# A change to a kernel

A Trainium2 kernel in Tile. Each change is traced through the code before it is run; then its result is given, and at the end why.

## The inputs

From the reference program:

~~~python
kernel_name = 'mk_conv_preact_d4_conv_nhwc128_e787d1'
~~~

The reference program's inputs, by name, type and shape:

~~~text
x: float32 [2, 128, 128, 128]
L0_conv_Wq: float32 [128, 128]
L0_conv_bq: float32 [128]
L0_conv_Wk: float32 [128, 128]
L0_conv_bk: float32 [128]
L0_conv_Wv: float32 [128, 128]
L0_conv_bv: float32 [128]
L0_conv_Wp: float32 [128, 128]
L0_conv_bp: float32 [128]
L0_conv_bias_table: float32 [2209, 4]
L1_conv_w1: float32 [128, 128, 16, 2]
L1_conv_w2: float32 [128, 128, 16, 2]
L1_conv_ff_w0: float32 [128, 512]
L1_conv_ff_b0: float32 [512]
L1_conv_ff_w1: float32 [512, 128]
L1_conv_ff_b1: float32 [128]
L1_conv_ln_g: float32 [128]
L1_conv_ln_b: float32 [128]
L2_conv_Wf: float32 [128, 128]
L2_conv_bf: float32 [128]
L2_conv_Wi: float32 [128, 128]
L2_conv_bi: float32 [128]
L2_conv_Wd: float32 [128, 128]
L2_conv_bd: float32 [128]
L2_conv_A_real: float32 [64, 7, 7]
L2_conv_A_imag: float32 [64, 7, 7]
L2_conv_B_real: float32 [64, 7, 7]
L2_conv_B_imag: float32 [64, 7, 7]
L3_conv_W_in: float32 [512, 128]
L3_conv_conv_w: float32 [256, 1, 3, 3]
L3_conv_conv_b: float32 [256]
L3_conv_x_proj_w: float32 [4, 40, 256]
L3_conv_dt_proj_w: float32 [4, 256, 8]
L3_conv_dt_proj_b: float32 [4, 256]
L3_conv_A_logs: float32 [1024, 16]
L3_conv_Ds: float32 [1024]
L3_conv_ln_w: float32 [256]
L3_conv_ln_b: float32 [256]
L3_conv_W_out: float32 [128, 256]
~~~

## The kernel

This version passes the check below. Parts that the changes do not touch are left out, as marked.

~~~python
import math
from contextlib import ExitStack, contextmanager
import numpy as np
import concourse.bass as bass
import concourse.tile as tile
from concourse import mybir
F32 = mybir.dt.float32
AF = mybir.ActivationFunctionType
ALU = mybir.AluOpType
PSUM = bass.MemoryType.PSUM
DRAM = bass.MemoryType.DRAM
P = 128
NB = 2
C = 128
HW = 128
# ... lines 16 to 20 left out
class Consts:
    def __init__(self, ctx, tc, ins):
        nc = tc.nc
        pool = ctx.enter_context(tc.tile_pool(name="consts", bufs=1))
        self.ident = pool.tile([P, P], F32, name="ident")
        nc.sync.dma_start(self.ident, ins["c_ident"])
# ... lines 27 to 32 left out
def rsqrt_of(nc, out, in_, eps, mhalf):
    nc.gpsimd.tensor_scalar(out, in_, eps, None, ALU.add)
    nc.gpsimd.tensor_tensor(out, out, mhalf, ALU.pow)
def group_affine(tc, cs, small, psum, stats, scale, shift, tag, ps_tag="gn_ps"):
# ... lines 37 to 44 left out
    nc.vector.tensor_tensor(dev, mv[:, 0:1], mean, ALU.subtract)
    var = small.tile([P, 1], F32, name=f"gn_var_{tag}", tag="gn_var")
    nc.vector.scalar_tensor_tensor(var, dev, dev, mv[:, 1:2], ALU.mult, ALU.add)
# ... lines 48 to 51 left out
    rsqrt_of(nc, scale, gvar, 1e-5, cs.mhalf[:, 0:1])
    nc.vector.tensor_scalar(shift, mean, scale, -1.0, ALU.mult, ALU.mult)
def halves_affine(tc, cs, small, psum, stats, scale, shift, tag):
# ... lines 55 to 59 left out
    nc.vector.tensor_tensor(low, cs.group[:, 0:half], cs.group[:, half:P], ALU.add)
# ... lines 61 to 65 left out
    def grouped(a, name):
        ps = psum.tile([P, 512], F32, name=f"hn_{name}_ps_{tag}", tag=f"hn_{name}_ps")
        nc.tensor.matmul(ps[:, 0:2], mat, a, start=True, stop=True)
        out = small.tile([P, 2], F32, name=f"hn_{name}_{tag}", tag=f"hn_{name}")
        nc.vector.tensor_copy(out, ps[:, 0:2])
# ... lines 71 to 78 left out
    nc.vector.tensor_tensor(dev, mv[:, :, 0], mean, ALU.subtract)
    nc.vector.tensor_tensor(dev, dev, dev, ALU.mult)
    nc.vector.tensor_tensor(dev, dev, mv[:, :, 1], ALU.add)
    var = merged(grouped(dev, "var"), "var")
    mean = merged(mean, "mean")
    rsqrt_of(nc, scale, var, 1e-5, cs.mhalf[:, 0:1])
    nc.vector.tensor_scalar(shift, mean, scale, -1.0, ALU.mult, ALU.mult)
@contextmanager
def in_order(tc):
# ... lines 88 to 94 left out
    last = {}
    for i in traced[start:]:
        prev = last.get(i.engine)
# ... lines 98 to 103 left out
        last[i.engine] = i
def layer0(tc, cs, ins, x, x1, stats1):
    nc = tc.nc
    NH, HD, WS, HS = 4, 32, 16, 8
# ... lines 108 to 110 left out
    with ExitStack() as ctx:
# ... lines 112 to 128 left out
        bias = w.tile([P, 2, NH, 1024], F32, name="relbias")
        tab = ins["table_rev"]
        for qt in range(2):
            for h in range(NH):
                for r in range(4):
# ... lines 134 to 140 left out
                    nc.scalar.dma_start(
                        bias[p0 : p0 + 32, qt, h, :].rearrange("p (a b) -> p a b", b=32), src
# ... lines 143 to 150 left out
        nc.vector.tensor_tensor(rowb, rowps[:, 0:P], bprow, ALU.add)
# ... lines 152 to 161 left out
        def stats_group(b, blk, g, ps, tag):
            xl = stats[b, blk]
            tps = ps.tile([P, 4, P], F32, name=f"xt_{b}_{blk}_{g}", tag=tag)
            for j in range(4):
                nc.tensor.transpose(tps[:, j, :], xl[:, 4 * g + j, :], cs.ident)
            nc.vector.bn_stats(stats[b][:, blk * 2 + g, :], tps.rearrange("p a b -> p (a b)"))
# ... lines 168 to 182 left out
        def strip_group(b, k, half, g, ps, tag):
            xl, flip = xs_[b, k, half]
            sc, sh = affine[b]
            tps = ps.tile([P, 4, P], F32, name=f"xq_{b}_{k}_{half}_{g}", tag=tag)
            for j in range(4):
                r = 4 * g + j
                nc.tensor.transpose(tps[:, j, :], xl[:, 7 - r if flip else r, :], cs.ident)
            r = 8 * half + 4 * g
            nc.vector.tensor_scalar(
                xs_[b, k][:, r : r + 4, HS : HS + HW], tps, sc, sh, ALU.mult, ALU.add
# ... lines 193 to 197 left out
        def keys(b, k, j):
# ... lines 199 to 206 left out
            nc.vector.tensor_scalar(
                kc[b, k].rearrange("p a b -> p (a b)")[:, cols], kps[:, 0:384],
                bcol["k"], None, ALU.add,
# ... lines 210 to 219 left out
        held = {}
        def residual(m):
# ... lines 222 to 229 left out
            nc.gpsimd.tensor_tensor(
                xres, xres, rowb.unsqueeze(1).to_broadcast([P, 2, C]), ALU.add
# ... lines 232 to 243 left out
        def queries(m):
# ... lines 245 to 255 left out
            nc.vector.tensor_scalar(
                turned(qT), qps[:, 0:256].rearrange("p (a q) -> p a q", q=P),
                bcol["q"], qscale, ALU.add, ALU.mult,
# ... lines 259 to 288 left out
        def biased(u, g, h):
# ... lines 290 to 297 left out
            nc.vector.tensor_tensor_reduce(
                v["s", qt][:, h, cols], v["sps", qt, g][h], bias[:, qt, h, cols],
                op0=ALU.add, op1=ALU.min, scale=-1.0, scalar=3.0e38,
                accum_out=v["nm", qt][:, g, h : h + 1],
            )
        def exponentials(u):
# ... lines 304 to 307 left out
            for h in range(NH):
                nc.scalar.activation(
                    s[:, h, :], s[:, h, :], AF.Exp, bias=nm[:, 2, h : h + 1], scale=-1.0,
                    accum_out=v["sums"][:, qt, h : h + 1],
                )
        def turn(u, c):
# ... lines 314 to 319 left out
            for j in range(4):
                k0 = (4 * g + j) * P
                nc.tensor.transpose(tps[:, j, :], v["s", qt][:, h, k0 : k0 + P], cs.ident)
# ... lines 323 to 351 left out
        def spread(m):
            v = held[m]
            rps = ps_m.tile([P, 512], F32, name=f"rps_{m}", tag="misc")
            for qt in range(2):
                nc.tensor.matmul(
                    rps[:, qt * P : (qt + 1) * P], v["recx"][:, qt, :], cs.ident,
# ... lines 358 to 370 left out
        def project(m):
# ... lines 372 to 381 left out
            nc.vector.tensor_tensor(
                xo, pps[:, 0:256].rearrange("p (a c) -> p a c", c=C), v["xres"], ALU.add
# ... lines 384 to 389 left out
        def measure(m):
            b, wh, ww = wins[m]
            v = held.pop(m)
            xps = ps_m.tile([P, 512], F32, name=f"xps_{m}", tag="misc")
            for qt in range(2):
                nc.tensor.transpose(xps[:, qt * P : (qt + 1) * P], v["xo"][:, qt, :], cs.ident)
            nc.vector.bn_stats(stats1[b][:, wh * NW + ww, :], xps[:, 0:256])
# ... lines 397 to 436 left out
        slots = 2 * len(wins)
        with in_order(tc):
# ... lines 439 to 450 left out
            for u in range(-1, slots + 3):
# ... lines 452 to 496 left out
                if second:
                    spread(m)
# ... lines 499 to 504 left out
                if first:
                    measure(m - 1)
                if live:
                    background(u)
def layer1(tc, cs, ins, x1, x2, stats1, stats2):
    nc = tc.nc
    NM, NCOMP, HID = 16, 32, 512
    with ExitStack() as ctx:
# ... lines 513 to 542 left out
        for b in range(NB):
            gts = []
            with tc.tile_pool(name=f"l1_x_{b}", bufs=3) as xpool, \
                 tc.tile_pool(name=f"l1_f_{b}", bufs=2) as fpool, \
                 tc.tile_pool(name=f"l1_psa_{b}", bufs=2, space=PSUM) as psa:
                for d in range(2):
                    f = fpool.tile([P, 48, HW], F32, name=f"f_{b}_{d}", tag="f")
                    for blk in range(8):
# ... lines 551 to 556 left out
                        for g in range(2):
# ... lines 558 to 562 left out
                            n1 = n0 + 8 * g
                            nc.scalar.activation(
                                f[:, :, n1 : n1 + 8].rearrange("c k n -> c n k"), fps,
                                AF.Copy, scale=sc[:, b : b + 1],
                            )
                    nc.vector.tensor_scalar(f[:, 0, :], f[:, 0, :], sh0[:, b : b + 1], None, ALU.add)
# ... lines 569 to 581 left out
                    for g in range(8):
                        tps = psa.tile([P, 4, P], F32, name=f"gtp_{b}_{d}_{g}", tag="gtps")
                        for j in range(4):
                            n0 = 4 * (4 * g + j)
                            nc.tensor.transpose(
                                tps[:, j, :], gm[:, n0 : n0 + 4, :].rearrange("o n k -> o (n k)"), cs.ident
# ... lines 588 to 593 left out
            with tc.tile_pool(name=f"l1_acc_{b}", bufs=1) as accp, \
# ... lines 595 to 598 left out
                for d in (1, 0):
                    for g in range(32):
# ... lines 601 to 608 left out
                        else:
                            part = acc[:, 4 * g : 4 * g + 4, :]
                            nc.vector.tensor_tensor(part, part, ips, ALU.add)
                for tb in range(32):
                    t = f"{b}_{tb}"
                    xr = mp.tile([P, 4, C], F32, name=f"xr1_{t}", tag="xr1")
                    nc.sync.dma_start(xr, x1[b, 4 * tb : 4 * tb + 4].rearrange("r w c -> w r c"))
                    h1 = mp.tile([P, 4, 512], F32, name=f"h1_{t}", tag="h1")
                    src = acc[:, 4 * tb : 4 * tb + 4, :].rearrange("o h w -> o (h w)")
                    for j in range(4):
                        hps = psb.tile([P, 512], F32, name=f"hps_{t}_{j}", tag="hps")
                        nc.tensor.matmul(hps, fw0[:, j * P : (j + 1) * P], src, start=True, stop=True)
                        nc.scalar.activation(h1[:, j, :], hps, AF.Relu, bias=fb0[:, j : j + 1])
# ... lines 622 to 630 left out
                    nc.vector.tensor_tensor(h2, ops, wide(rows["ff_b1"]), ALU.add)
                    st = mp.tile([P, 4, 6], F32, name=f"st1_{t}", tag="st1")
                    mv = mp.tile([P, 4, 2], F32, name=f"mv1_{t}", tag="mv1")
                    for r in range(4):
                        nc.vector.bn_stats(st[:, r, :], h2[:, r, :])
# ... lines 636 to 638 left out
                    for r in range(4):
                        nc.vector.tensor_scalar(
                            h2[:, r, :], h2[:, r, :], mv[:, r, 0:1], rstd[:, r : r + 1],
                            ALU.subtract, ALU.mult,
                        )
                    nc.gpsimd.tensor_tensor(xr, xr, wide(rows["ln_b"]), ALU.add)
                    nc.vector.tensor_tensor(h2, h2, wide(rows["ln_g"]), ALU.mult)
                    xo = mp.tile([P, 4, C], F32, name=f"xo1_{t}", tag="xo1")
                    nc.vector.tensor_tensor(xo, h2, xr, ALU.add)
                    xps = psc.tile([P, 4, P], F32, name=f"xps1_{t}", tag="xps1")
                    for r in range(4):
                        nc.tensor.transpose(xps[:, r, :], xo[:, r, :], cs.ident)
                    xps = xps.rearrange("p a b -> p (a b)")
                    nc.vector.bn_stats(stats2[b][:, tb, :], xps)
                    xT = mp.tile([P, 512], F32, name=f"xT1_{t}", tag="xT1")
                    nc.scalar.copy(xT, xps)
                    nc.sync.dma_start(x2[b, :, 512 * tb : 512 * tb + 512], xT)
def layer2(tc, cs, ins, x2, x3, stats2, stats3):
    nc = tc.nc
    HC = C // 2
    N = 512
    STEPS = HW * HW // (2 * N)
    with ExitStack() as ctx:
# ... lines 662 to 674 left out
        one_col = w.tile([P, 1], F32, name="one_col")
        nc.gpsimd.memset(one_col, 1.0)
        eps_col = w.tile([P, 1], F32, name="eps_col")
        nc.gpsimd.memset(eps_col, 1e-8)
        minus = w.tile([P, P], F32, name="minus")
        nc.vector.tensor_scalar(minus, cs.ident, -1.0, None, ALU.mult)
# ... lines 681 to 692 left out
        bias = w.tile([P, NB, 3, 2], F32, name="bias")
        with tc.tile_pool(name="l2_gn_ps", bufs=1, space=PSUM) as gps:
            for b in range(NB):
# ... lines 696 to 699 left out
                for r in range(2):
                    cols = slice(r * HC, (r + 1) * HC)
                    for p0 in (0, HC):
                        nc.tensor.matmul(
                            aps[p0 : p0 + HC, r, :], cs.ident[:, cols], st, start=True, stop=True
# ... lines 705 to 708 left out
                                start=True, stop=True,
                            )
                nc.vector.tensor_copy(aff[:, :, b, :], aps)
                nc.vector.tensor_tensor(bias[:, b], bcol, bps, ALU.add)
                nc.vector.tensor_scalar(bias[:, b, 0], bias[:, b, 0], 2.0, None, ALU.add)
                nc.vector.tensor_scalar(wg[:, b], wcat, st[:, 0:1], None, ALU.mult)
        ps_g = pool("l2_ps_g", 2, space=PSUM)
        ps_a = pool("l2_ps_a", 1, space=PSUM)
        ps_s = pool("l2_ps_s", 1, space=PSUM)
        halves = ((0, 0), (HC, 1))
        held = {}
        V, A = nc.vector, nc.scalar
        def over(a, n=NB):
            return a.unsqueeze(1).to_broadcast([P, n, N])
        def pairs(a):
            return a.unsqueeze(1).to_broadcast([P, 2, NB, N])
        def both(a):
            return a.unsqueeze(1).unsqueeze(1).to_broadcast([P, 2, NB, N])
        def tile_of(i, name, shape, pl=one, tag=None):
            held.setdefault(i, {})[name] = t = pl.tile(shape, F32, name=f"{name}_{i}", tag=tag or f"l2{name}")
            return t
        D, W, H = [P, 2, NB, N], [P, NB, N], [P, N]
        def load(i):
            xT = tile_of(i, "xT", [P, NB, 2 * N], two)
            p0 = 2 * N * i
            for b in range(NB):
                nc.sync.dma_start(xT[:, b, :], x2[b, :, p0 : p0 + 2 * N])
            tab = tile_of(i, "tab", [P, 2 * N])
            nc.sync.dma_start(tab, ins["c_fft"][:, p0 : p0 + 2 * N])
        def load_halves(i):
            xh = tile_of(i, "xh", D, two)
            for q, h in halves:
                p0 = 2 * N * i + N * h
                for r in range(2):
                    nc.sync.dma_start(
                        xh[q : q + HC, r],
# ... lines 745 to 751 stand in the diff
                    nc.sync.dma_start(
                        x3[:, r * HC : (r + 1) * HC, p0 : p0 + N].rearrange("b c n -> c b n"),
                        xh[q : q + HC, r],
                    )
        def kernels(i, j, name):
            ps = tile_of(i, name, [P, 2, N], ps_a, "l2aps")
            for r in range(2):
                for q, h in halves:
                    nc.tensor.matmul(
                        ps[q : q + HC, r, :], ker[:, j, r, :], held[i]["tab"][:, h * N : (h + 1) * N],
                        start=True, stop=True,
                    )
            return ps
        def gate(i, j, r):
            ps = tile_of(i, f"g{j}{r}", W, ps_g, "l2gps")
            for b in range(NB):
                for q, h in halves:
                    nc.tensor.matmul(
                        ps[q : q + HC, b, :], wg[:, b, j, r * HC : (r + 1) * HC],
                        held[i]["xT"][:, b, h * N : (h + 1) * N], start=True, stop=True,
                    )
        def gated(i, j, r, out, func):
            for b in range(NB):
                A.activation(out[:, r, b], held[i][f"g{j}{r}"][:, b], func, bias=bias[:, b, j, r : r + 1])
        def front(i):
            h = lambda n: held[i][n]
            def a1():
                ps = kernels(i, 0, "aps")
                A.activation(tile_of(i, "sq", [P, 2, N]), ps, AF.Square)
            def a2():
                V.tensor_tensor(tile_of(i, "mag", H), h("sq")[:, 0], h("sq")[:, 1], ALU.add)
            def a3():
                A.activation(h("mag"), h("mag"), AF.Sqrt, bias=eps_col)
            def a4():
                V.tensor_scalar(tile_of(i, "rec", H), h("mag"), 1e-8, None, ALU.add)
            def a5():
                V.reciprocal(h("rec"), h("rec"))
            def a6():
                A.activation(h("mag"), h("mag"), AF.Sigmoid)
            def a7():
                V.scalar_tensor_tensor(h("rec"), h("mag"), 0.95, h("rec"), ALU.mult, ALU.mult)
            def a8():
                V.tensor_tensor(tile_of(i, "ar", [P, 2, N], two), h("aps"), over(h("rec"), 2), ALU.mult)
            def a9():
                A.activation(tile_of(i, "sq", [P, 2, N]), h("ar"), AF.Square)
            def a10():
                V.tensor_tensor(tile_of(i, "al", H, two), h("sq")[:, 0], h("sq")[:, 1], ALU.add)
                kernels(i, 1, "bps")
            def a11():
                A.copy(tile_of(i, "br", [P, 2, N]), h("bps"))
            def f1(r):
                if r == 0:
                    tile_of(i, "f", D, two)
                gated(i, 0, r, h("f"), AF.Sigmoid)
            def i1(r):
                if r == 0:
                    tile_of(i, "ig", D)
                gated(i, 1, r, h("ig"), AF.Sigmoid)
            def d1(r):
                if r == 0:
                    tile_of(i, "e", D)
                gated(i, 2, r, h("e"), AF.Abs)
            def d2(r):
# ... lines 815 to 839 stand in the diff
                        scale=aff[:, r, b, 0:1], bias=aff[:, r, b, 1:2],
                    )
            def v1():
                V.tensor_tensor(tile_of(i, "v", D, two), h("xn"), both(h("br")[:, 0]), ALU.mult)
            def v2():
                V.tensor_tensor(h("xn"), h("xn"), both(h("br")[:, 1]), ALU.mult)
            def v3():
                V.tensor_tensor(h("v")[:, 0], h("v")[:, 0], h("xn")[:, 1], ALU.subtract)
            def v4():
                V.tensor_tensor(h("v")[:, 1], h("v")[:, 1], h("xn")[:, 0], ALU.add)
            def v5():
                V.tensor_tensor(h("v"), h("v"), h("ig"), ALU.mult)
# ... lines 852 to 861 stand in the diff
            f, x = v["f"], v["v"]
            ar, ai = v["ar"][:, 0], v["ar"][:, 1]
            t, d, u, t2, S, p, q, b = (
                tile_of(i, n, W) for n in ("t", "d", "u", "t2", "S", "p", "q", "b")
            )
            m1 = tile_of(i, "m1", D)
            m2 = tile_of(i, "m2", D, tag="l2s")
            hv = tile_of(i, "hv", D, tag="l2ln")
            tt, stt = V.tensor_tensor, V.scalar_tensor_tensor
            sq = lambda o, a: A.activation(o, a, AF.Square)
            M, AD, SU = ALU.mult, ALU.add, ALU.subtract
            def last(r):
                ps = tile_of(i, f"xs{r}", W, ps_s, "l2sps")
                for n in range(NB):
                    nc.tensor.matmul(ps[:, n], cs.ident, v["xh"][:, r, n], start=True, stop=False)
# ... lines 877 to 905 stand in the diff
                lambda: tt(b, S, q, AD),
                lambda: tt(q, q, d, M),
                lambda: tt(q, q, t2, SU),
                lambda: tt(t, d, b, M),
# ... lines 910 to 917 stand in the diff
            load_halves(0)
            for i in range(-1, STEPS):
                if i + 2 < STEPS and i >= 0:
                    load(i + 2)
                elif i < 0:
                    load(1)
                    load_halves(1)
                ahead = front(i + 1) if i + 1 < STEPS else []
                behind = back(i) if i >= 0 else []
                n = max(len(behind), 1)
                for j in range(n):
                    if behind:
# ... lines 930 to 939 stand in the diff
    VEC = (3, 4, 5, 6, 7, 8)
    with ExitStack() as ctx:
        pool = lambda name, bufs, **kw: ctx.enter_context(tc.tile_pool(name=name, bufs=bufs, **kw))
        w = pool("l3a_w", 1)
        two = pool("l3a_two", 2)
        three = pool("l3a_three", 3)
        ps_t = pool("l3a_ps_t", 2, space=PSUM)
        ps_z = pool("l3a_ps_z", 2, space=PSUM)
        ps_c = pool("l3a_ps_c", 2, space=PSUM)
        win = w.tile([P, 256], F32, name="win")
        nc.sync.dma_start(win, ins["winT"][:, 0:256])
        cw = w.tile([P, len(MAT), 256], F32, name="cw")
        nc.sync.dma_start(cw.rearrange("p t e -> p (t e)"), rows_of(ins["conv_w_t"], len(MAT) * 256))
        cv = w.tile([P, 9, 2], F32, name="cv")
        nc.sync.dma_start(cv.rearrange("p t e -> p (t e)"), cols_of(ins["conv_w_t"], 9 * 256))
        cb = w.tile([P, 2], F32, name="cb")
        nc.sync.dma_start(cb, cols_of(ins["L3_conv_conv_b"], 256))
        nc.vector.tensor_tensor(
            cw, cw, win.unsqueeze(1).to_broadcast([P, len(MAT), 256]), ALU.mult
        )
        for b in range(NB):
            for hg in range(4):
                xpad = two.tile([P, 34, 130], F32, name=f"xpad_{b}_{hg}", tag="xpad")
                nc.gpsimd.memset(xpad[:, :, 0:1], 0.0)
                nc.gpsimd.memset(xpad[:, :, 129:130], 0.0)
                if hg == 0:
                    nc.gpsimd.memset(xpad[:, 0:1, 1:129], 0.0)
                if hg == 3:
                    nc.gpsimd.memset(xpad[:, 33:34, 1:129], 0.0)
                r = max(32 * hg - 1, 0)
                end = min(32 * hg + 33, HW)
                while r < end:
                    n = min(8, end - r)
                    xl = two.tile([P, 8, HW], F32, name=f"x3l_{b}_{hg}_{r}", tag="x3l")
                    nc.sync.dma_start(
                        xl[:, 0:n, :].rearrange("c r w -> c (r w)"), x3[b, :, r * HW : (r + n) * HW]
                    )
                    p0 = r - 32 * hg + 1
                    nc.scalar.activation(
                        xpad[:, p0 : p0 + n, 1:129], xl[:, 0:n, :], AF.Identity,
                        bias=sh[:, b : b + 1], scale=sc[:, b : b + 1],
# ... lines 981 to 983 left out
                for e in range(2):
# ... lines 985 to 999 left out
                    for g in range(4):
# ... lines 1001 to 1011 left out
                        for i, tap in enumerate(VEC):
                            dy, dx = tap // 3, tap % 3
                            r = 8 * g + dy
                            nc.vector.scalar_tensor_tensor(
                                acc, xz[:, r : r + 8, dx : dx + HW], cv[:, tap, e : e + 1],
                                cps if i == 0 else acc, ALU.mult, ALU.add,
                            )
                        nc.scalar.activation(
                            xwe[:, :, 8 * g : 8 * g + 8, :].rearrange("p g r w -> p r g w"),
                            acc.rearrange("p r (g w) -> p r g w", w=32),
                            AF.Silu, bias=cb[:, e : e + 1],
                        )
                for wg in range(4):
                    t = f"{b}_{hg}_{wg}"
                    xv = two.tile([P, 2, 32, 32], F32, name=f"xv_{t}", tag="xv")
                    for e in range(2):
                        nc.gpsimd.tensor_copy(xv[:, e], xw[e][:, wg].rearrange("p h w -> p w h"))
                        nc.sync.dma_start(
                            xs[0, b, hg, wg, :, e, :], xw[e][:, wg].rearrange("p h w -> p (h w)")
                        )
                        nc.sync.dma_start(
                            xs[1, b, hg, wg, :, e, :], xv[:, e].rearrange("p w h -> p (w h)")
                        )
                    xt = two.tile([P, 8, 256], F32, name=f"xt_{t}", tag="xt")
                    for g in range(4):
                        tps = ps_t.tile([P, 2, 2, P], F32, name=f"xtps_{t}_{g}", tag="x3t")
                        for j in range(2):
                            for e in range(2):
                                h0 = 4 * (2 * g + j)
                                nc.tensor.transpose(
                                    tps[:, j, e, :],
                                    xw[e][:, wg, h0 : h0 + 4, :].rearrange("p h w -> p (h w)"),
                                    cs.ident,
# ... lines 1045 to 1049 left out
def layer3_scan(tc, cs, ins, xs, xst, ys):
    nc = tc.nc
    NS, DR, NX, T = 16, 8, 40, 512
    with ExitStack() as ctx:
# ... lines 1054 to 1064 left out
        tc.keep_in_program_order(
            nc.scalar.preload_act_table_set("natural_log_exp_and_others")
# ... lines 1067 to 1082 left out
        nc.vector.tensor_tensor(dsk[:, 0], dsk[:, 0], dsk[:, 1], ALU.add)
        na = w.tile([P, 4, 32], F32, name="na")
        nc.sync.dma_start(na, ins["A_logs_t"])
        nc.scalar.activation(na, na, AF.Exp)
# ... lines 1087 to 1096 left out
        held = {}
# ... lines 1098 to 1102 left out
        def load_x(i):
# ... lines 1104 to 1106 left out
            nc.sync.dma_start(xc, xs[k % 2, b, hg, wg, :, :, sub * T : sub * T + T])
# ... lines 1108 to 1125 left out
            def f(i):
                k = parts[i][1]
                v = held[i]
                if e == 0:
                    v["xps"] = ps_m.tile([P, T], F32, name=f"xdps_{tag_of(i)}", tag="misc")
                nc.tensor.matmul(
                    v["xps"][0:NX, :], xpw[:, k, e, :], v["xc"][:, e, :],
                    start=(e == 0), stop=(e == 1),
                )
# ... lines 1135 to 1140 left out
            nc.sync.dma_start(v["cd"], xd[DR + NS : NX, :])
            v["xd"] = xd
        def turn_b(i):
            v = held[i]
            v["bps"] = ps_m.tile([P, 4, NX], F32, name=f"btps_{tag_of(i)}", tag="misc")
            for j in range(4):
                nc.tensor.transpose(
                    v["bps"][:, j, :], v["xd"][0:NX, j * P : (j + 1) * P], cs.ident[0:NX, 0:NX]
                )
        def turned_b(i):
            v = held[i]
            v["bt"] = two.tile([P, 4, NX], F32, name=f"bt_{tag_of(i)}", tag="bt")
            nc.vector.tensor_copy(v["bt"], v["bps"])
        def ranks(e):
            def f(i):
                k = parts[i][1]
                v = held[i]
                ps = ps_m.tile([P, T], F32, name=f"dtps_{tag_of(i)}_{e}", tag="misc")
                nc.tensor.matmul(
                    ps, dtw[:, k, e * P : (e + 1) * P], v["xd"], start=True, stop=True
                )
                v.setdefault("dps", []).append(ps)
            return f
        def softplus_a(i):
            v = held[i]
            ae = one.tile([P, 2, T], F32, name=f"ae_{tag_of(i)}", tag="ae")
            for e in range(2):
                nc.scalar.activation(ae[:, e, :], v["dps"][e], AF.Abs)
            nc.scalar.activation(ae, ae, AF.Exp, scale=-1.0)
            v["ae"] = ae
        def softplus_b(i):
            v = held[i]
            up = one.tile([P, 2, T], F32, name=f"up_{tag_of(i)}", tag="up")
            nc.vector.tensor_scalar(up, v["ae"], 1.0, None, ALU.add)
            v["up"] = up
        def softplus_c(i):
            v = held[i]
# ... lines 1178 to 1197 stand in the diff
            for n in range(4):
                src = bass.AP(dd.tensor, dd.offset, [[T, 32], [32 * T, 8], [1, T]])
                nc.sync.dma_start(db[32 * n : 32 * n + 32], src)
            cb = two.tile([P, 4, T], F32, name=f"cb_{t}", tag="cb")
            cd = v["cd"]
            for n in range(4):
                src = bass.AP(cd.tensor, cd.offset + n * T, [[0, 32], [4 * T, 4], [1, T]])
                nc.sync.dma_start(cb[32 * n : 32 * n + 32], src)
            v["db"], v["cb"] = db, cb
        def turn(g):
            def f(i):
                v = held[i]
                tps = ps_m.tile([P, 2, 2, P], F32, name=f"dltps_{tag_of(i)}_{g}", tag="misc")
                for j in range(2):
                    for e in range(2):
                        p0 = (2 * g + j) * P
                        nc.tensor.transpose(tps[:, j, e, :], v["dl"][:, e, p0 : p0 + P], cs.ident)
                v.setdefault("tps", []).append(tps)
            return f
        def turned(g):
            def f(i):
                v = held[i]
                if g == 0:
                    v["du"] = two.tile([P, 4, 256], F32, name=f"du_{tag_of(i)}", tag="du")
                nc.vector.tensor_tensor(
                    v["du"][:, 2 * g : 2 * g + 2, :], v["ut"][:, 2 * g : 2 * g + 2, :],
                    v["tps"][g].rearrange("p j e d -> p j (e d)"), ALU.mult,
                )
            return f
        def skip(e):
            def f(i):
                k = parts[i][1]
                v = held[i]
                if e == 0:
                    v["ysb"] = one.tile([P, 2, T], F32, name=f"ysb_{tag_of(i)}", tag="ysb")
                ysb, yps = v["ysb"], v["yps"]
                if k < 2:
                    nc.vector.scalar_tensor_tensor(
                        ysb[:, e, :], v["xc"][:, e, :], dsk[:, 0, k, e : e + 1], yps[e],
                        ALU.mult, ALU.add,
                    )
                else:
                    nc.vector.tensor_copy(ysb[:, e, :], yps[e])
            return f
        def unturn(g):
            def f(i):
                v = held[i]
                tps = ps_m.tile([P, 2, 2, P], F32, name=f"ytps_{tag_of(i)}_{g}", tag="misc")
                for j in range(2):
                    for e in range(2):
                        p0 = (2 * g + j) * P
                        nc.tensor.transpose(tps[:, j, e, :], v["ysb"][:, e, p0 : p0 + P], cs.ident)
                v.setdefault("ytps", []).append(tps)
            return f
        def store(i):
            b, k, s, sub = parts[i]
            v = held.pop(i)
            yt = one.tile([P, 4, 256], F32, name=f"yt_{tag_of(i)}", tag="yt")
            for g in range(2):
                nc.scalar.copy(
                    yt[:, 2 * g : 2 * g + 2, :], v["ytps"][g].rearrange("p j e d -> p j (e d)")
                )
            i0 = 8 * s + 4 * sub
            if k % 2 == 0:
                dst = ys[b, k].rearrange("(i j) d -> j i d", j=P)[:, i0 : i0 + 4, :]
            else:
                dst = ys[b, k].rearrange("(j i) d -> j i d", i=P)[:, i0 : i0 + 4, :]
            nc.sync.dma_start(dst, yt)
        steps = [
            (-15, "end", load_x), (-10, "end", load_u),
# ... lines 1268 to 1275 stand in the diff
        ]
        def at(g, place):
            for r, where, step in steps:
                i, rest = divmod(g - r, 8)
                if where == place and rest == 0 and 0 <= i < len(parts):
                    step(i)
        def exponentials(g):
            i, s = divmod(g, 8)
            q, e = divmod(s, 2)
            k = parts[i][1]
            da = three.tile([P, 4, T], F32, name=f"da_{tag_of(i)}_{s}", tag="da")
            for j in range(4):
                c = 8 * q + 4 * e + j
                nc.scalar.activation(
                    da[:, j, :], held[i]["db"][:, 4 * e + j, :], AF.Exp, scale=na[:, k, c : c + 1]
                )
            held[i][("da", s)] = da
        def products(g):
            i, s = divmod(g, 8)
            q, half = divmod(s, 2)
            v = held[i]
            but = five.tile([P, 2, 8, 4, 32], F32, name=f"but_{tag_of(i)}_{s}", tag="but")
            v[("but", q, half)] = but
            bt = v["bt"]
            du = v["du"].rearrange("p t (g c) -> p t g c", c=32)
            for j in range(2):
# ... lines 1302 to 1308 stand in the diff
                        )
                    else:
                        nc.scalar.activation(
                            but[:, j, :, n, :], du[:, tb], AF.Copy, scale=bt[:, tb, c : c + 1]
                        )
        def sums(g):
            i, s = divmod(g, 8)
            q, e = divmod(s, 2)
            v = held[i]
            if q == 0:
                v.setdefault("yps", {})[e] = ps_y.tile(
                    [P, T], F32, name=f"yps_{tag_of(i)}_{e}", tag=f"yps{e}"
                )
            hs = v.pop(("hs", s))
            for j in range(4):
                nc.tensor.matmul(
                    v["yps"][e][32 * j : 32 * j + 32, :], sel, hs[:, j, :],
                    start=(q == 0), stop=(q == 3),
                )
        def tiles(g):
            i, s = divmod(g, 8)
            q, e = divmod(s, 2)
            b, k, _, _ = parts[i]
            rev = k >= 2
            v = held[i]
            if (b, k) not in states:
                states[(b, k)] = two.tile([P, 32], F32, name=f"state_{b}_{k}", tag="state")
                nc.gpsimd.memset(states[(b, k)], 0.0)
            state = states[(b, k)]
            da = v.pop(("da", s))
            hs = three.tile([P, 4, T], F32, name=f"hs_{tag_of(i)}_{s}", tag="hs")
            c0 = 8 * q + 4 * e
            for j in range(4):
                ups = ps_u.tile([P, T], F32, name=f"ups_{tag_of(i)}_{s}_{j}", tag="ups")
                for tb in range(4):
                    nc.tensor.transpose(
                        ups[:, tb * P : (tb + 1) * P],
                        v[("but", q, tb // 2)][:, tb % 2, 4 * e + j].rearrange("p n c -> p (n c)"),
                        cs.ident,
# ... lines 1348 to 1351 left out
                nc.vector.tensor_tensor_scan(
                    o, a, u, state[:, c0 + j : c0 + j + 1], ALU.mult, ALU.add
# ... lines 1354 to 1356 left out
        def kept(g):
# ... lines 1358 to 1360 left out
            last = hs[:, :, 0:1] if k >= 2 else hs[:, :, T - 1 : T]
            nc.scalar.copy(states[(b, k)][:, 4 * s : 4 * s + 4].unsqueeze(2), last)
# ... lines 1363 to 1369 left out
        slots = 8 * len(parts)
        with in_order(tc):
            for g in range(-15, slots + 7):
# ... lines 1373 to 1377 left out
                at(g, "mid")
# ... lines 1379 to 1389 left out
                at(g, "end")
def layer3_out(tc, cs, ins, x3, ys, out, sc, sh):
    nc = tc.nc
    D = 256
    with ExitStack() as ctx:
# ... lines 1395 to 1397 left out
        ps = pool("l3c_ps", 2, space=PSUM)
        wz = w.tile([P, D], F32, name="wz")
# ... lines 1400 to 1402 left out
        lnw = w.tile([P, D], F32, name="lnw")
        nc.sync.dma_start(lnw, rows_of(ins["L3_conv_ln_w"], D))
        lnb = w.tile([P, D], F32, name="lnb")
        nc.sync.dma_start(lnb, rows_of(ins["L3_conv_ln_b"], D))
        wide = lambda a: a.unsqueeze(1).to_broadcast([P, 4, D])
        for b in range(NB):
            for it in range(32):
# ... lines 1410 to 1413 left out
                yl = two.tile([P, 4, 4, D], F32, name=f"yl_{t}", tag="yl")
# ... lines 1415 to 1419 left out
                nc.scalar.activation(
                    xT, xl, AF.Identity, bias=sh[:, b : b + 1], scale=sc[:, b : b + 1]
                )
                z = two.tile([P, 4, D], F32, name=f"z_{t}", tag="z")
                for g in range(2):
                    zps = ps.tile([P, 2, D], F32, name=f"zps_{t}_{g}", tag="zps")
# ... lines 1426 to 1428 left out
                y = two.tile([P, 4, D], F32, name=f"y_{t}", tag="y")
                nc.gpsimd.tensor_tensor(yl[:, 0], yl[:, 0], yl[:, 2], ALU.add)
                nc.vector.tensor_tensor(y, yl[:, 1], yl[:, 3], ALU.add)
                nc.vector.tensor_tensor(y, y, yl[:, 0], ALU.add)
                st = two.tile([P, 4, 6], F32, name=f"st3_{t}", tag="st3")
                mv = two.tile([P, 4, 2], F32, name=f"mv3_{t}", tag="mv3")
                for r in range(4):
                    nc.vector.bn_stats(st[:, r, :], y[:, r, :])
# ... lines 1437 to 1439 left out
                for r in range(4):
                    nc.vector.tensor_scalar(
                        y[:, r, :], y[:, r, :], mv[:, r, 0:1], rstd[:, r : r + 1],
                        ALU.subtract, ALU.mult,
                    )
                nc.vector.tensor_tensor(y, y, wide(lnw), ALU.mult)
                nc.gpsimd.tensor_tensor(y, y, wide(lnb), ALU.add)
                nc.vector.tensor_tensor(y, y, z, ALU.mult)
                yT = two.tile([P, 4, 2, P], F32, name=f"yT_{t}", tag="yT")
                for g in range(2):
                    yps = ps.tile([P, 2, 2, P], F32, name=f"yTp_{t}_{g}", tag="yTp")
                    for j in range(2):
                        for e in range(2):
                            nc.tensor.transpose(
                                yps[:, j, e, :], y[:, 2 * g + j, e * P : (e + 1) * P], cs.ident
                            )
                    nc.scalar.copy(yT[:, 2 * g : 2 * g + 2], yps)
                ops = ps.tile([P, 4, C], F32, name=f"ops3_{t}", tag="ops3")
                for r in range(4):
                    nc.tensor.matmul(ops[:, r, :], xl[:, r, :], cs.ident, start=True, stop=False)
# ... lines 1460 to 1466 left out
def program(tc, ins, out):
    nc = tc.nc
    with ExitStack() as ctx:
        dram = ctx.enter_context(tc.tile_pool(name="scratch", bufs=1, space=DRAM))
        cs = Consts(ctx, tc, ins)
# ... lines 1472 to 1475 left out
        xs = dram.tile([2, NB, 4, 4, P, 2, 1024], F32, name="xs")
# ... lines 1477 to 1490 left out
        layer3_conv(tc, cs, ins, x3, xs, xst, sc, sh)
        layer3_scan(tc, cs, ins, xs, xst, ys)
# ... lines 1493 to 1563 left out
~~~

## The check

Each version is built for the chip and then run in the instruction-level simulator with its race detector on. The run must end, and the outputs must be finite and agree with the reference within bounds. A version can fail by a data race, a semaphore race, a deadlock, NaN or inf, wrong values, a read of memory that it has not written, or a refusal by the build. The simulator fills memory that was never written with NaN and refuses most reads of bytes that still belong to an earlier tile. Tile gives a tile its slot at its first write; tiles of one tag take their slots in the order in which the code first writes them, while other ready work may be reordered; a deadlock over slots is found when the kernel is built.

## Change 1, to the kernel above

~~~diff
--- before.py
+++ after.py
@@ -745,7 +745,7 @@
                         x2[:, r * HC : (r + 1) * HC, p0 : p0 + N].rearrange("b c n -> c b n"),
                     )
         def store(i):
-            xh = held.pop(i)["xh"]
+            xh = held[i]["xh"]
             for q, h in halves:
                 p0 = 2 * N * i + N * h
                 for r in range(2):
@@ -815,25 +815,31 @@
                 if r == 0:
                     tile_of(i, "s", D)
                 gated(i, 2, r, h("s"), AF.Relu)
-            def d3():
-                nc.scalar.preload_act_table_set("natural_log_exp_and_others")
-                A.activation(h("e"), h("e"), AF.Exp, scale=-1.0)
-            def d4():
-                A.activation(tile_of(i, "up", D), h("e"), AF.Identity, bias=one_col)
-            def d5():
-                A.activation(tile_of(i, "ln", D), h("up"), AF.Ln)
-                V.scalar_tensor_tensor(h("up"), h("up"), -1.0, h("e"), ALU.add, ALU.subtract)
+            def d3(r):
+                if r == 0:
+                    nc.scalar.preload_act_table_set("natural_log_exp_and_others")
+                A.activation(h("e")[:, r], h("e")[:, r], AF.Exp, scale=-1.0)
+            def d4(r):
+                if r == 0:
+                    tile_of(i, "up", D)
+                A.activation(h("up")[:, r], h("e")[:, r], AF.Identity, bias=one_col)
+            def d5(r):
+                if r == 0:
+                    tile_of(i, "ln", D)
+                A.activation(h("ln")[:, r], h("up")[:, r], AF.Ln)
+            def c5():
+                V.scalar_tensor_tensor(h("e"), h("up"), -1.0, h("e"), ALU.add, ALU.subtract)
             def d6(r):
                 ps = tile_of(i, f"sp{r}", W, ps_s, "l2sps")
                 for b in range(NB):
                     nc.tensor.matmul(ps[:, b], cs.ident, h("s")[:, r, b], start=True, stop=False)
                     nc.tensor.matmul(ps[:, b], cs.ident, h("ln")[:, r, b], start=False, stop=False)
-                    nc.tensor.matmul(ps[:, b], minus, h("up")[:, r, b], start=False, stop=True)
+                    nc.tensor.matmul(ps[:, b], minus, h("e")[:, r, b], start=False, stop=True)
             def d7(r):
                 V.scalar_tensor_tensor(h("ig")[:, r], h(f"sp{r}"), 0.1, h("ig")[:, r], ALU.mult, ALU.mult)
             def n1(r):
                 if r == 0:
-                    tile_of(i, "xn", D, tag="l2e")
+                    tile_of(i, "xn", D, tag="l2up")
                 for b in range(NB):
                     A.activation(
                         h("xn")[:, r, b], h("xh")[:, r, b], AF.Identity,
@@ -852,10 +858,10 @@
             g = lambda j, r: (lambda: gate(i, j, r))
             k = lambda f, r: (lambda: f(r))
             return [
-                a1, g(0, 0), a2, g(0, 1), a3, a4, a5, a6, k(f1, 0), k(f1, 1), g(1, 0), a7, a8,
-                g(1, 1), a9, k(i1, 0), a10, k(i1, 1), g(2, 0), a11, g(2, 1), k(d1, 0), k(d2, 0),
-                k(d1, 1), k(d2, 1), d3, d4, d5, k(d6, 0), k(n1, 0), k(d7, 0), k(d6, 1), k(n1, 1),
-                k(d7, 1), v1, v2, v3, v4, v5,
+                g(2, 0), k(d1, 0), k(d2, 0), g(2, 1), k(d1, 1), k(d2, 1), a1, k(d3, 0), k(d3, 1),
+                a2, k(d4, 0), k(d4, 1), k(d5, 0), k(d5, 1), g(0, 0), a3, a4, g(0, 1), c5, a5, a6,
+                k(d6, 0), k(f1, 0), g(1, 0), k(f1, 1), g(1, 1), a7, k(i1, 0), a8, k(i1, 1), a9,
+                k(n1, 0), k(d7, 0), k(d6, 1), a10, k(n1, 1), a11, k(d7, 1), v1, v2, v3, v4, v5,
             ]
         def back(i):
             v = held[i]
@@ -877,29 +883,40 @@
                     nc.tensor.matmul(ps[:, n], cs.ident, hv[:, r, n], start=False, stop=False)
                     nc.tensor.matmul(ps[:, n], cs.ident, m1[:, r, n], start=False, stop=True)
                 A.copy(v["xh"][:, r], ps)
+            def measure(r):
                 for n in range(NB):
-                    V.bn_stats(stats3[n][:, r * STEPS + i, :], ps[:, n])
+                    V.bn_stats(stats3[n][:, r * STEPS + i, :], v[f"xs{r}"][:, n])
+                if r == 1:
+                    store(i)
+                    if i + 2 < STEPS:
+                        load_halves(i + 2)
+            v["end"] = [lambda: last(0), lambda: measure(0), lambda: last(1), lambda: measure(1)]
+            end = held[i - 1]["end"] if i else 4 * [lambda: None]
             return [
+                end[0],
                 lambda: tt(t, f[:, 0], f[:, 1], AD),
                 lambda: (tt(t, t, over(ar), M), sq(u, t)),
                 lambda: tt(d, f[:, 0], f[:, 1], M),
                 lambda: (tt(d, d, over(v["al"]), M), sq(q, d)),
-                lambda: tt(m1, x, both(ar), M),
+                end[1],
+                end[2],
                 lambda: tt(u, u, d, SU),
                 lambda: (tt(t2, u, d, SU), sq(S, t2)),
-                lambda: tt(m2, x, both(ai), M),
                 lambda: tt(p, t, t2, M),
+                lambda: stt(b, t, 1.0, u, AD, AD),
                 lambda: stt(S, q, -2.0, S, M, AD),
                 lambda: (tt(S, p, S, M), sq(q, p)),
-                lambda: stt(b, t, 1.0, u, AD, AD),
                 lambda: (tt(u, d, u, M), sq(t2, u)),
-                lambda: tt(m1[:, 0], m1[:, 0], m2[:, 1], SU),
-                lambda: tt(m1[:, 1], m1[:, 1], m2[:, 0], AD),
+                end[3],
+                lambda: tt(m1, x, both(ar), M),
+                lambda: tt(m2, x, both(ai), M),
                 lambda: tt(p, p, u, SU),
                 lambda: stt(p, p, 1.0, b, AD, M),
                 lambda: tt(b, p, q, AD),
                 lambda: tt(q, q, d, M),
                 lambda: (tt(u, q, t2, SU), sq(q, S), sq(t2, u)),
+                lambda: tt(m1[:, 0], m1[:, 0], m2[:, 1], SU),
+                lambda: tt(m1[:, 1], m1[:, 1], m2[:, 0], AD),
                 lambda: tt(m1, m1, f, M),
                 lambda: tt(S, S, u, SU),
                 lambda: stt(S, S, 1.0, b, AD, M),
@@ -910,8 +927,6 @@
                 lambda: stt(q, q, 1.0, t, AD, SU),
                 lambda: tt(hv, x, pairs(q), M),
                 lambda: tt(m1, m1, pairs(b), M),
-                lambda: last(0),
-                lambda: last(1),
             ]
         with in_order(tc):
             load(0)
@@ -930,10 +945,8 @@
                         behind[j]()
                     for step in ahead[len(ahead) * j // n : len(ahead) * (j + 1) // n]:
                         step()
-                if i >= 0:
-                    store(i)
-                    if i + 2 < STEPS:
-                        load_halves(i + 2)
+            for step in held[STEPS - 1]["end"]:
+                step()
 def layer3_conv(tc, cs, ins, x3, xs, xst, sc, sh):
     nc = tc.nc
     MAT = (0, 1, 2)
@@ -1178,20 +1191,29 @@
             dl = one.tile([P, 2, T], F32, name=f"dl_{tag_of(i)}", tag="dl")
             nc.scalar.activation(dl, v["up"], AF.Ln)
             v["dl"] = dl
-        def softplus_d(i):
-            v = held[i]
-            nc.vector.scalar_tensor_tensor(v["ae"], v["up"], -1.0, v["ae"], ALU.add, ALU.subtract)
+        def softplus_d(e):
+            def f(i):
+                v = held[i]
+                ps = v["dps"][e]
+                nc.vector.scalar_tensor_tensor(ps, ps, 0.0, v["ae"][:, e, :], ALU.max, ALU.add)
+            return f
         def softplus_e(e):
             def f(i):
-                dl, dps = held[i]["dl"], held[i]["dps"]
+                v = held[i]
+                ps = v["dps"][e]
                 nc.vector.scalar_tensor_tensor(
-                    dl[:, e, :], dps[e], 0.0, dl[:, e, :], ALU.max, ALU.add
-                )
+                    ps, v["up"][:, e, :], -1.0, ps, ALU.add, ALU.subtract
+                )
+            return f
+        def softplus_f(e):
+            def f(i):
+                v = held[i]
+                dl = v["dl"][:, e, :]
+                nc.vector.tensor_tensor(dl, dl, v["dps"][e], ALU.subtract)
             return f
         def spread(i):
             v = held[i]
             t = tag_of(i)
-            nc.vector.tensor_tensor(v["dl"], v["dl"], v["ae"], ALU.subtract)
             dd = dr.tile([2, P, T], F32, name=f"dd_{t}", tag="dd")
             nc.sync.dma_start(dd.rearrange("e p t -> p e t"), v["dl"])
             db = two.tile([P, 8, T], F32, name=f"db_{t}", tag="db")
@@ -1268,8 +1290,9 @@
             (-10, 1, project(0)), (-10, 2, project(1)), (-9, "head", projected),
             (-8, 0, turn_b), (-8, 1, ranks(0)), (-8, 2, ranks(1)),
             (-7, "head", softplus_a), (-7, 0, turned_b), (-7, 2, softplus_b),
-            (-6, "mid", softplus_c), (-6, 0, softplus_d),
-            (-5, 0, softplus_e(0)), (-5, 1, softplus_e(1)), (-5, 2, spread),
+            (-6, "mid", softplus_c), (-6, 0, softplus_d(0)), (-6, 1, softplus_d(1)),
+            (-6, 2, softplus_e(0)), (-6, 3, softplus_e(1)),
+            (-5, 0, softplus_f(0)), (-5, 1, softplus_f(1)), (-5, 2, spread),
             (-4, 0, turn(0)), (-4, 1, turn(1)), (-3, 0, turned(0)), (-3, 1, turned(1)),
             (9, 3, skip(0)), (10, 3, skip(1)), (13, 2, unturn(0)), (13, 3, unturn(1)),
             (14, "head", store),
@@ -1302,7 +1325,7 @@
                 tb = 2 * half + j
                 for n in range(4):
                     c = DR + 4 * q + n
-                    if n == 3:
+                    if n == 3 and (tb < 3 or q % 2):
                         nc.gpsimd.tensor_tensor(
                             but[:, j, :, n, :], du[:, tb],
                             bt[:, tb, c : c + 1].unsqueeze(2).to_broadcast([P, 8, 32]), ALU.mult,
~~~

### Trace

1. The hunks, in the diff's order.
 - `store` reads `held[i]["xh"]` instead of popping `held[i]`.
 - `d3`, `d4`, `d5` are split per `r`. `c5` writes `e` (tag `l2e`) in place of `up`, and `d6` multiplies `minus` by `e`. `xn` moves from tag `l2e` to `l2up`.
 - The `front` list is reordered so that the `g(2, r)`, `d1`, `d2` steps come first.
 - `back` gains `measure(r)`. The `last`/`measure` steps of step i run inside `back(i + 1)`, and `m1`, `m2` move later.
 - The main loop loses `store`/`load_halves` and gains a drain of `held[STEPS - 1]["end"]`.
 - Softplus in the scan works in place in the `dps` PSUM tiles (tag `misc`), with new step places.
 - `products` sends some n == 3 items to the ScalarE branch.

2. List lengths decide the interleaving. The new `front` list has 9 + 12 + 10 + 12 = 43 entries. The new `back` list, with the unchanged lines from `tt(b, S, q, AD)` to `tt(t, d, b, M)`, has 34. So n = 34. At trip j, `behind[j]()` runs first, then `ahead[43*j//34 : 43*(j+1)//34]`. For i = -1, n is 1 and the whole of `front(0)` runs in list order.

3. Is `xh` loaded before it is read? In iteration i, `end[3]` is `measure(1)` of step i-1, at j = 14, and it calls `load_halves(i + 1)` in the loop's numbering. `n1(0)` of step i+1 is entry 31, at j = 24 or later. For i = 0, `load_halves(1)` was already traced at i = -1. In the last iteration the load is skipped by `if i + 2 < STEPS` when the closure's index reaches 14 of 16. The tile of step i-1 is stored just before the new load, so the pair of slots in `two` suffices.

4. `l2sps`, traced as a single slot of two banks (`ps_s = pool("l2_ps_s", 1, space=PSUM)`; [128, 2, 512] fp32 is 4 KiB a partition). In iteration i it is used by `last(0)` at j = 0, `measure(0)` at 5, `last(1)` at 6, `measure(1)` at 14. `d6(0)` is entry 21, at j = 17 (43*17//34 = 21, 43*18//34 = 22). `d7(0)` and `d6(1)` are entries 32 and 33, both at j = 26 (32 to 33), and `d7(1)` is entry 37, at j = 30. Each user ends before the next begins, and the following iteration starts with `last(0)`. Note for later: `sp1` can be written only after `d7(0)` has read `sp0`.

5. `l2ln`: `hv` of step i-1 is read by `last(1)` at j = 6, and `ln` of step i+1 is first written by `d5(0)`, entry 12, at j = 10. Its readers `d6(0)`, `d6(1)` are at 17 and 26, and `hv` of step i is written at j = 32. These do not cross.

6. `l2up` and `l2e`: `c5`, entry 19, at j = 15 is the last reader of `up`. `xn` is first written by `n1(0)` after it, at j = 24, and is finished by `v4` in the same iteration. `e` keeps its bytes until `d6(1)`, and the next `e` is first written by `d1(0)` in the next iteration. No name is read before it is written: `d4(0)` creates `up` and `d5(0)` creates `ln`.

7. `l2s` has two users: `tile_of(i, "s", D)`, first written in `d2(0)`, and `m2 = tile_of(i, "m2", D, tag="l2s")`, a line that the diff leaves alone. Both use the default pool `one`. How many slots does `one` have? Its creation is left out. Its printed tiles add up to roughly 100 KiB a partition per slot (`sq`, `mag`, `rec`, `br`, `tab`, `ig`, `e`, `s`, `up`, `ln`, `m1` and eight of shape W), and the tiles of `two` (`xT`, `xh`, `ar`, `al`, `f`, `v`) take about 76 KiB in two slots. Two slots in `one` would need about 276 KiB, beyond the 224 KiB per partition that the Trainium skill's SBUF page gives for trn2. So `one` holds one slot per tag.

8. In iteration i = 0, `d2(0)` of step 1 is entry 2, at j = 2, and takes the `l2s` slot for `s_1`. Its readers are the matmuls of `d6(0)` at j = 17 and `d6(1)` at j = 26. The first write of `m2_0` is `tt(m2, x, both(ai), M)`, behind entry 16, at j = 16. So `m2_0` must wait for `d6(1)` of step 1 to release `s_1`.

9. Could `m2_0` take the slot first? Tiles of one tag are first written in code order. The dataflow agrees: `c5` of step 1 at j = 15 is earlier on VectorE and needs `d4`, `d3` and so the ScalarE queue beyond `d2`. So `s_1` is first.

10. Does `d6(1)` need anything behind `m2_0`? It writes `sp1` in the only `l2sps` slot, which is freed when `d7(0)` has read `sp0`. `d7(0)` is `V.scalar_tensor_tensor(...)`, a VectorE instruction at j = 26, traced after `m2_0` at j = 16. `in_order` links each instruction to `last.get(i.engine)`, so on VectorE `d7(0)` follows `m2_0`; part of its body is left out, but the per-engine chain is printed. The cycle is `m2_0` -> release of `s_1` -> `d6(1)` -> release of `sp0` -> `d7(0)` -> `m2_0`.

11. For comparison, the old order had `m2` at behind entry 7, with its last use at entry 14, and `d2(0)` at ahead entry 22 of 38, about j = 18 of 31. There `m2` ended before `s` began. Moving `d2` to the front and `m2` later inverts the sharing.

12. Scan hunk: each `scalar_tensor_tensor` has one PSUM tensor input, `ps`, beside an SBUF one, which the PSUM page of the Trainium skill allows. `max(x, 0) + ae`, then `up - 1 - ps`, then `dl - ps` gives the old sum. The `dps` tiles were read up to (-5, 1) before and are now too. The `products` change only moves work between legal engines.

13. The finding of step 10 is met in the first iteration with a `back`, on every schedule that respects the per-engine chain, while the kernel is being built. No other fault was found before it. The forecast is a deadlock over the `l2s` slot.

Verdict before the run: it deadlocks (chance of passing: 4 in 100).

### Result

The version deadlocked.

~~~text
DeadlockException: Deadlock detected!
Tile tab_2_42810 (needed by I-42811, InstDMACopy from kernel.py::737) is waiting for a slot of tag 'l2tab' of pool 'l2_one' (bufs=1); all of that tag's slots are held by tab_1_42685.
Tile m2_0_42821 (needed by I-42893, InstTensorTensor from kernel.py::912) is waiting for a slot of tag 'l2s' of pool 'l2_one' (bufs=1); all of that tag's slots are held by s_1_42834.
Tile sp1_1_42943 (needed by I-42944, InstMatmult from kernel.py::835) is waiting for a slot of tag 'l2sps' of pool 'l2_ps_s' (bufs=1); all of that tag's slots are held by sp0_1_42896.
If the tiles on a line above must be live at the same time, raise bufs= for their tag or give some of them another tag.
  line 1583, in kernel: with tile.TileContext(nc) as tc:
~~~

## Trying a fix

Step 10 found this fault. Its cycle ties `m2_0` (kernel.py::912), held off by `s_1`, to `sp1_1` (835), held off by `sp0_1`. `tab_2` (737) waits behind the same block: `tab_1` is released only after the `bps` matmuls of step 1, which TensorE issues after `d6(1)`.

~~~diff
--- before.py
+++ after.py
@@ -872,5 +872,5 @@
             )
             m1 = tile_of(i, "m1", D)
-            m2 = tile_of(i, "m2", D, tag="l2s")
+            m2 = tile_of(i, "m2", D, tag="l2up")
             hv = tile_of(i, "hv", D, tag="l2ln")
             tt, stt = V.tensor_tensor, V.scalar_tensor_tensor
~~~

In `l2up`, `up` ends with `c5` at j = 15, `m2` runs from 16 to 23, and `xn` begins with `n1(0)` at 25, so no lifetimes cross. The shape is D throughout, so no space is added. The tight spot left is the sync queue: `load_halves` follows the waiting `tab` load, but the `bps` matmuls need nothing behind `n1(0)`. Left-out pool sizes, and the scan's changed PSUM steps, which have not yet been run, keep some risk. Chance of passing: 88 in 100.

The patched version passed the check.

The run confirms that moving `m2` to `l2up` cures the fault for the check, and that the sync queue order feared in the forecast closes no second circle. The patch keeps every hunk of the change. It gives up some freedom: `m2` must wait for the last read of `up`, and `xn` for that of `m2`. The scan hunks passed with the rest, though no run tested them alone. The patched version was not run on a chip.

## Why change 1 failed

The rule that decides the case comes from the message and the code: the one slot of a tag with bufs=1 frees only after its holder's last use, so that use must not depend, over any engine's order or any other tag, on the tile that waits for the slot.

Before the change these lines were safe by their places in the lists: `m2` lived from entry 7 to 14 of `back`, and `s` began only at j = 18.

On a chip. The build stops while the instructions are being ordered, so no program exists and nothing reaches a chip.

The trace in hindsight. Steps 8 to 10 decided it, and the message bears them out.

False or loose counts:
- Step 6, "`c5`, entry 19": it is entry 18 in the trace's own counting from 0; j = 15 holds.
- Step 6, `xn` "at j = 24": `n1(0)` is entry 31, first reached at j = 25.
- Step 11, "entry 22 of 38, about j = 18 of 31": this is loose only if 38 and 31 are read as lengths. They are the last indices from 0, the old lists hold 39 and 32 entries, and j = 18 holds.
- Step 7, "roughly 100 KiB" and "about 276 KiB": the tiles named sum to 96 KiB, giving 268 KiB with 76 for `two`; still over 224.

Step 7 inferred the left-out slot count, and step 10 rested on the partly hidden `in_order`. The message settles bufs=1 for `l2_one` and `l2_ps_s`. Step 13 found no other fault, and the pass of the patched version agrees.

To carry over. When steps of overlapping iterations are reordered under per-engine program order, list the first write and last use of every tile sharing a tag whose slots, one or more, can all be held at once. Then check that the waiting write does not stand, on its engine, ahead of an instruction that the holder's last reader needs, here through a second one-slot tag.
